# A change to a kernel

A Trainium2 kernel in Tile. Each change is traced through the code before it is run; then its result is given, and at the end why.

## The inputs

From the reference program:

~~~python
kernel_name = 'mk_gnn_preln_d1_gnn_r8_98e71b'
_drawn_inputs = setup_inputs
def setup_inputs(seed: int=0):
    np.random.seed(seed)
    _w = jnp.asarray
    def _rec_inputs():
        import jax
        import jax.numpy as jnp
        _gk = jax.random.key(seed)
        x = -0.0005121 + 1.001 * jax.random.normal(jax.random.fold_in(_gk, 1), (12500, 64), jnp.float32)
        _s = jax.random.randint(jax.random.fold_in(_gk, 2), (100000,), 0, 12500, jnp.int32)
        _d = jax.random.randint(jax.random.fold_in(_gk, 3), (100000,), 0, 12500, jnp.int32)
        _loop = jnp.arange(12500, dtype=jnp.int32)
        src = jnp.concatenate([_s, _d, _loop])
        dst = jnp.concatenate([_d, _s, _loop])
        _o = jnp.argsort(dst, stable=True)
        src = src[_o]
        dst = dst[_o]
        edge_weight1 = jax.random.uniform(jax.random.fold_in(_gk, 12), (212500, 1), jnp.float32, 0.0, 0.999999)
        return (x, src, dst, edge_weight1)
    x, src, dst, edge_weight1 = _rec_inputs()
    def _L0_gnn_setup():
        import jax, jax.numpy as jnp
        import numpy as np
        N_NODES = 6250
        N_EDGES = 100000
        NODE_NF = 64
        HIDDEN_NF = 128
        def _linear_params(key, fan_in, fan_out):
            kw, kb = jax.random.split(key)
            bound = 1.0 / np.sqrt(fan_in)
            W = jax.random.uniform(kw, (fan_in, fan_out), minval=-bound, maxval=bound, dtype=jnp.float32)
            b = jax.random.uniform(kb, (fan_out,), minval=-bound, maxval=bound, dtype=jnp.float32)
            return (W, b)
        key = jax.random.key(seed)
        ks = jax.random.split(key, 8)
        h = jax.random.normal(ks[0], (N_NODES, NODE_NF), dtype=jnp.float32)
        row = jax.random.randint(ks[1], (N_EDGES,), 0, N_NODES)
        col = jax.random.randint(ks[2], (N_EDGES,), 0, N_NODES)
        dist = jax.random.uniform(ks[3], (N_EDGES, 1), dtype=jnp.float32)
        eW1, eb1 = _linear_params(ks[4], 2 * NODE_NF + 1, HIDDEN_NF)
        eW2, eb2 = _linear_params(ks[5], HIDDEN_NF, HIDDEN_NF)
        nW1, nb1 = _linear_params(ks[6], HIDDEN_NF + NODE_NF, HIDDEN_NF)
        nW2, nb2 = _linear_params(ks[7], HIDDEN_NF, NODE_NF)
        return {'h': h, 'row': row, 'col': col, 'dist': dist, 'eW1': eW1, 'eb1': eb1, 'eW2': eW2, 'eb2': eb2, 'nW1': nW1, 'nb1': nb1, 'nW2': nW2, 'nb2': nb2}
    _L0_gnn_all = _L0_gnn_setup()
    _L0_gnn_in = {k: v for k, v in _L0_gnn_all.items() if k in ('eW1', 'eb1', 'eW2', 'eb2', 'nW1', 'nb1', 'nW2', 'nb2')}
    del _L0_gnn_all
    return {'x': x, 'src': src, 'dst': dst, 'edge_weight1': edge_weight1, 'L0_gnn_eW1': _L0_gnn_in['eW1'], 'L0_gnn_eb1': _L0_gnn_in['eb1'], 'L0_gnn_eW2': _L0_gnn_in['eW2'], 'L0_gnn_eb2': _L0_gnn_in['eb2'], 'L0_gnn_nW1': _L0_gnn_in['nW1'], 'L0_gnn_nb1': _L0_gnn_in['nb1'], 'L0_gnn_nW2': _L0_gnn_in['nW2'], 'L0_gnn_nb2': _L0_gnn_in['nb2']}
def setup_inputs(seed=0):
    import zlib
    import numpy as np
    out = dict(_drawn_inputs(seed))
    spreads = {}
    factors = {'edge_weight1': 43.543, 'L0_gnn_eb1': 2.706, 'L0_gnn_nb1': 4.602}
    for name, (base, spread) in spreads.items():
        noise = np.random.default_rng([zlib.crc32(name.encode()), seed]).standard_normal(out[name].shape)
        drawn = base * np.exp(spread * noise) if base else spread * noise
        out[name] = jnp.asarray(drawn.astype(out[name].dtype))
    for name, factor in factors.items():
        out[name] = (out[name] * factor).astype(out[name].dtype)
    return out
~~~

## The kernel

This version passes the check below. Parts that the changes do not touch are left out, as marked.

~~~python
import itertools
from contextlib import ExitStack
import concourse.bass as bass
import concourse.tile as tile
from concourse import mybir
from concourse._compat import with_exitstack
from concourse.masks import make_identity
F32 = mybir.dt.float32
F16 = mybir.dt.float16
BF16 = mybir.dt.bfloat16
I32 = mybir.dt.int32
AF = mybir.ActivationFunctionType
OP = mybir.AluOpType
AX = mybir.AxisListType
PSUM = bass.MemoryType.PSUM
DRAM = bass.MemoryType.DRAM
P = 128
L = 125
WL = 58
STEP = 25
SPAN = 3 * STEP + WL
FEW = 12
HB = 64
BLK = 1024
HALF = BLK // 2
TB = BLK // P
PAIR = 2 * BLK
G = 4
W = 144
EPS = 1e-5
LEVELS = [(1, 18, 0), (1, 32, 0), (2, 58, 32), (2, 79, 96), (2, 101, 96), (2, 123, 96), (2, 145, 96), (2, 165, 128)]
LEVELS += [(1, 184, 0), (1, 194, 32), (1, 202, 96), (1, 208, 128)]
ENDS = [P * sum(n for n, _, _ in LEVELS[: w + 1]) for w in range(len(LEVELS))]
SURE = [end - spare for end, (_, _, spare) in zip(ENDS, LEVELS)]
ROWS = ENDS[-1]
CAP = ROWS // P
FIRST = 4
ZP, ZB = 96, 5
FILL0, FILL_EACH, FILL_LATE = 22, 2, 8
AFTER = mybir.DependencyInfo(mybir.DependencyClass.Sync, mybir.DependencyReason.DATA)
def rows_of(ap, parts):
    return bass.AP(tensor=ap.tensor, offset=ap.offset, ap=[[0, parts], [1, ap.shape[-1]]])
@with_exitstack
def tile_gnn(ctx: ExitStack, tc: tile.TileContext, x, src, dst, ew, eW1, eb1, eW2, eb2, nW1, nb1, nW2, nb2, out):
    nc = tc.nc
    N, D = x.shape
    H = eW2.shape[0]
    E = src.shape[0]
    assert D == 64 and H == P and N % L == 0
    NB = N // L
    assert NB % G == 0 and NB <= P
    NP = -(-E // PAIR)
    LAST = E - (NP - 1) * PAIR
    PAD = PAIR - LAST
    assert LEVELS[-1][1] == -(-E // BLK) and PAD < BLK and PAD % FEW == 0 and (-PAD) % HALF >= FEW
    const = ctx.enter_context(tc.tile_pool(name="const", bufs=1))
    dram = ctx.enter_context(tc.tile_pool(name="dram", bufs=1, space=DRAM))
    q = dram.tile([(NB * CAP + 1) * P, W], F32, name="q")
    zeros = const.tile([ZP, P * G * W // ZP], F32, name="zeros")
# ... lines 60 to 63 left out
        for w, (_, _, spare) in enumerate(LEVELS)
        for r in range(SURE[w], ENDS[w], P)
        for B in range(0, NB // G, ZB)
# ... lines 67 to 69 left out
    def fill(w, B, r):
        part = quads[B : B + ZB, r * G * W : min(r + P, ENDS[w]) * G * W].rearrange("b (r n) -> r b n", r=ZP)
        i = nc.scalar.dma_start(part, zeros[:, None, : part.shape[-1]].to_broadcast(list(part.shape))).ins
        for group in ("rows", "loads"):
            tc.declare_no_dep(i, group=group, reason="rows of ranks that lie before the empty slots")
        tc.add_to_no_dep_group(f"fills{w}", i)
        filled[w].append(i.name)
    def rows16(dma, to, of):
        for part in (slice(0, 112), slice(112, L)):
            dma(to[part], of[part])
    CH = 12
    NE, EARLY = 16, 30
    x_rows = x.rearrange("(l b) d -> l b d", b=NB)
    ident = const.tile([P, P], F32, name="ident")
    make_identity(nc, ident)
    identb = const.tile([P, P], BF16, name="identb")
    nc.vector.tensor_copy(identb, ident)
    part_i = const.tile([P, 1], I32, name="part_i")
    nc.gpsimd.iota(part_i, pattern=[[0, 1]], base=0, channel_multiplier=1)
    part = const.tile([P, 1], F32, name="part")
    nc.vector.tensor_copy(part, part_i)
    part1 = const.tile([P, 1], F32, name="part1")
    nc.vector.tensor_scalar(part1, part, 1.0, None, op0=OP.add)
    nodes_i = const.tile([P, L], I32, name="nodes_i")
    nc.gpsimd.iota(nodes_i, pattern=[[1, L]], base=1, channel_multiplier=0)
    ahead_i = const.tile([P, P], I32, name="ahead_i")
    nc.gpsimd.iota(ahead_i, pattern=[[1, P]], base=0, channel_multiplier=-1)
    early_i = const.tile([P, TB, TB], I32, name="early_i")
    nc.gpsimd.iota(early_i, pattern=[[1, TB], [-1, TB]], base=0, channel_multiplier=0)
    nodes1 = const.tile([P, L], F32, name="nodes1")
    nc.vector.tensor_copy(nodes1, nodes_i)
    w1 = const.tile([P, 2, H], F32, name="w1")
    w1n = const.tile([P, H], F32, name="w1n")
# ... lines 103 to 106 left out
    eb1b = const.tile([P, H], F32, name="eb1b")
    nc.gpsimd.dma_start(eb1b, rows_of(eb1, P))
    w1d = const.tile([P, H], F32, name="w1d")
    nc.gpsimd.dma_start(w1d, rows_of(eW1[2 * D : 2 * D + 1, :], P))
    w2 = const.tile([P, H], F32, name="w2")
    nc.gpsimd.dma_start(w2, eW2)
    w1g = const.tile([P, H], F32, name="w1g")
    nc.gpsimd.dma_start(w1g, nW1[D:, :])
    w2n = const.tile([P, D], F32, name="w2n")
    nc.gpsimd.dma_start(w2n, nW2)
    nb1c = const.tile([P, 1], F32, name="nb1c")
    nc.gpsimd.dma_start(nb1c, bass.AP(tensor=nb1.tensor, offset=nb1.offset, ap=[[1, P], [1, 1]]))
    b2r = const.tile([1, G, H], F32, name="b2r")
    nc.gpsimd.dma_start(b2r, bass.AP(tensor=eb2.tensor, offset=eb2.offset, ap=[[0, 1], [0, G], [1, H]]))
    eb2r = b2r[:, 0, :]
    nb2b = const.tile([P, D], F32, name="nb2b")
    nc.gpsimd.dma_start(nb2b, rows_of(nb2, P))
    same = const.tile([P, 1], F32, name="same")
    plus = const.tile([P, 1], F32, name="plus")
# ... lines 126 to 129 left out
    ones = const.tile([1, P], F32, name="ones")
    nc.vector.memset(ones, 1.0)
    before = const.tile([P, P], BF16, name="before")
    nc.vector.tensor_scalar(before, ahead_i, 0.0, float(G), op0=OP.is_gt, op1=OP.mult)
    every = const.tile([P, P], BF16, name="every")
    nc.vector.memset(every, float(G))
    early = const.tile([P, TB, TB], F32, name="early")
    nc.vector.tensor_scalar(early, early_i, 0.0, float(G), op0=OP.is_gt, op1=OP.mult)
    bad = const.tile([P, 2], F32, name="bad")
    nc.vector.memset(bad, 0.0)
    ta = dram.tile([P * NB, H], F32, name="ta")
    tb = dram.tile([P * NB, H], F32, name="tb")
    dests = dram.tile([NP, 2, 2, HALF], BF16, name="dests")
    tb0 = dram.tile([P * NE, H], F32, name="tb0")
    ta_buckets, tb_buckets = (t.rearrange("(l b) f -> l b f", b=NB) for t in (ta, tb))
    def product(s, hr, ps, tag, to):
        abs_ = []
        for a in range(2):
            half = slice(a * D, (a + 1) * D)
            ab = ps.tile([P, G // 2, H], F32, name="ab", tag=tag)
            for i in range(G // 2):
                nc.tensor.matmul(ab[:, i], hr[half, i, :], w1[half, s, :], start=True, stop=True)
            abs_.append(ab)
        for a in range(2):
            nc.scalar.copy(to.rearrange("l (i a) h -> l a i h", a=2)[:, a], abs_[a])
    hd = dram.tile([P, NB // 2, P], F32, name="hd")
    bkE = const.tile([P, 2 * TB, NP], F32, name="bkE")
    locE = const.tile([P, 2 * TB, NP], F32, name="locE")
    offE = const.tile([P, 2 * TB, NP], F32, name="offE")
    base_i = const.tile([1, NP], I32, name="base_i")
    NW = 3
    wins = [const.tile([P, 2, 2, H], F32, name=f"win{i}") for i in range(NW)]
    for win in wins:
        nc.vector.memset(win, 0.0)
    def extra_rows(dma):
        for win in wins:
            for i, row in enumerate((eW1[2 * D : 2 * D + 1, :], eb1)):
                of = bass.AP(tensor=row.tensor, offset=row.offset, ap=[[0, 1], [0, 2], [1, H]])
                for a in range(2):
                    at = a * HB + WL + i
                    dma(win[at : at + 1, :, a, :], of)
    out_rows = out.rearrange("(l b) d -> l b d", b=NB)
    def nodes_in(B, sb):
        b = B * G
        xr = sb.tile([L, G, D], F32, name="xr")
        rows16(nc.sync.dma_start, xr, x_rows[:, b : b + G, :])
        nc.gpsimd.tensor_tensor(xr, xr, nb2b[:L, None, :].to_broadcast([L, G, D]), op=OP.add)
        hr = sb.tile([P, G // 2, P], F32, name="hrn")
        nc.sync.dma_start(hr, hd[:, b // 2 : b // 2 + G // 2, :])
        return xr, hr
    def nodes(B, xr, hr, ps, sb, tag):
        b = B * G
        zs = sb.tile([P, 2, G // 2, L], F32, name="zs")
        z = [ps.tile([P, G // 2, L], F32, name="z", tag=tag) for _ in range(2)]
        for a in range(2):
            nc.tensor.matmul(z[a], w1g, aggT[:, b + a : b + G : 2, :], start=True, stop=False)
        for a in range(2):
            half = slice(a * D, (a + 1) * D)
            nc.tensor.matmul(z[a], w1n[half, :], hr[half, :, :L], start=False, stop=True)
        for a in range(2):
            nc.scalar.activation(zs[:, a], z[a], AF.Silu, bias=nb1c)
        yield
        o = ps.tile([L, G, D], F32, name="o", tag=tag)
        for t in range(G):
            nc.tensor.matmul(o[:, t, :], zs[:, t % 2, t // 2, :], w2n, start=True, stop=True)
        yield
        os_ = sb.tile([L, G, D], F32, name="os")
        nc.vector.tensor_tensor(os_, o, xr, op=OP.add)
        yield
        rows16(nc.sync.dma_start, out_rows[:, b : b + G, :], os_)
    NQ = 4
    ld = ctx.enter_context(tc.tile_pool(name="ld", bufs=2))
    wk = ctx.enter_context(tc.tile_pool(name="wk", bufs=2))
    cnt = ctx.enter_context(tc.tile_pool(name="cnt", bufs=1))
    qsp = ctx.enter_context(tc.tile_pool(name="qs", bufs=8))
    top = ctx.enter_context(tc.tile_pool(name="to", bufs=4))
    with ExitStack() as work:
        mm = work.enter_context(tc.tile_pool(name="mm", bufs=4, space=PSUM))
        p2p = work.enter_context(tc.tile_pool(name="p2", bufs=2, space=PSUM))
        sgp = work.enter_context(tc.tile_pool(name="sg", bufs=2, space=PSUM))
        work.enter_context(
            tc.manual_schedule(
                engines={mybir.EngineType.PE, mybir.EngineType.DVE, mybir.EngineType.Activation, mybir.EngineType.SP}
            )
        )
        base = cnt.tile([P, NB], F32, name="base")
        nc.vector.memset(base, -1.0)
        full = cnt.tile([P, NB], F32, name="full")
        mine = cnt.tile([P, TB, NB], F32, name="mine")
# ... lines 219 to 221 left out
        def load_rows(s):
            if s < nblocks:
                p, g = s // 2, s % 2
                if g == 0:
                    bc = ld.tile([P, 2, HALF], BF16, name="bc")
# ... lines 227 to 234 left out
        def windows(p):
            table, end = (tb, NB * P) if 2 * p >= EARLY else (tb0, NE * P) if p else (tb0[: G * P], G * P)
            assert 2 * p < EARLY or len(done_b) == NB // G
            at = nc.sync.value_load(base_i[:, p : p + 1], min_val=0, max_val=end - SPAN)
            for a in range(2):
                rows = table[bass.ds(at, SPAN), :]
                of = [[H, WL], [2 * STEP * H, 2], [1, H]]
                of = bass.AP(tensor=rows.tensor, offset=rows.offset + a * STEP * H, ap=of)
                nc.sync.dma_start(wins[p % NW][a * HB : a * HB + WL, :, a, :], of)
        def load(s):
            if s < nblocks:
                p, g = s // 2, s % 2
                if g == 0:
                    if p != 1:
                        windows(p)
                    lists[p][1] = ld.tile([P, 2, HALF], F32, name="pick")
                blk[s] += [wins[p % NW][:, g], lists[p][1][:, g]]
            if s:
                load_rows(s + 1)
# ... lines 254 to 268 left out
        def count(s):
            if s < nblocks:
# ... lines 271 to 274 left out
                oh = wk.tile([P, TB, NB], BF16, name="oh")
# ... lines 276 to 281 left out
                each = wk.tile([P, NB], BF16, name="each")
# ... lines 283 to 297 left out
            if limits:
                u = wk.tile([P, NB], F32, name="u")
                v = wk.tile([P, 1], F32, name="v")
# ... lines 301 to 308 left out
            here = mm.tile([P, 2, NB], F32, name="here", tag="mm")
            nc.tensor.matmul(here[:, 0], before, each, start=True, stop=True)
            nc.tensor.matmul(here[:, 1], every, each, start=True, stop=True)
            if g == 0:
# ... lines 313 to 315 left out
                eq = wk.tile(wide, F32, name="eq")
# ... lines 317 to 320 left out
                pre = wk.tile([P, 2 * TB], F32, name="pre")
# ... lines 322 to 327 left out
            rank = wk.tile([P, TB], F32, name="rank")
            nc.vector.tensor_reduce(rank, mine, AX.X, OP.add)
            to = top.tile([P, TB], I32, name="to")
# ... lines 331 to 335 left out
        def send(s):
            p, g = s // 2, s % 2
            assert p in scaled
            _, win, pick, to = blk.pop(s)
            n = min(BLK, E - s * BLK)
            nt = -(-n // P)
            yield
            two = [2 if G + t < nt else 1 for t in range(min(G, nt))]
            qps = [mm.tile([P, 2, 2, H], F32, name="qp", tag="mm") for _ in range(2)]
            for t, k in enumerate(two):
                nc.tensor.matmul(
                    qps[t // 2][:, t % 2, :k], pick[:, t * P : (t + 1) * P], win[:, :k], start=True, stop=True
                )
            parts = []
            for i, qp in enumerate(qps):
                qs = qsp.tile([P, 2, 2, W], F32, name="qs")
                mine = [(t, k) for t, k in enumerate(two) if t // 2 == i]
                same = [(slice(0, 2), 2)] if mine == [(2 * i, 2), (2 * i + 1, 2)] else [
                    (slice(t % 2, t % 2 + 1), k) for t, k in mine
                ]
                for ts, k in same:
                    nc.scalar.copy(qs[:, ts, :k, :H], qp[:, ts, :k, :])
                parts.append((i, same, qs))
            for i, same, qs in parts:
                places = locE[:, g * TB : (g + 1) * TB, p].rearrange("p (a i t) -> p i t a", a=2, i=2)
                for ts, k in same:
                    at = places[:, i, ts, :k]
                    nc.scalar.copy(qs[:, ts, :k, H:], at[:, :, :, None].to_broadcast(list(at.shape) + [W - H]))
                for a in range(2):
                    for t in range(2 * i, 2 * i + 2):
                        j = a * G + t
                        if j >= nt:
                            continue
                        k = min(P, n - j * P)
                        ins = nc.gpsimd.indirect_dma_start(
                            out=q[:],
                            out_offset=bass.IndirectOffsetOnAxis(ap=to[:k, j : j + 1], axis=0),
                            in_=qs[:k, t % 2, a, :],
                            in_offset=None,
                        ).ins
                        tc.declare_no_dep(ins, group="rows", reason="each edge has a row of its own")
                        tc.declare_no_dep(ins, group="loads", reason="loaded ranks were full before")
                        for w in filled:
                            if s < ready_at[w]:
                                tc.declare_no_dep(ins, group=f"fills{w}", reason="ranks before the empty slots")
                            for zeroed in filled[w] if s >= ready_at[w] else []:
                                tc.add_manual_dep(ins, zeroed, AFTER)
                        tc.add_to_no_dep_group("rows", ins)
                        tc.add_to_no_dep_group(f"rows{needed[s]}", ins)
                        last_rows[s] = ins
                yield
        last_rows = {}
        def send_all(s0, s1):
            for s in range(s0, s1):
                load(s + 2)
                i, rest = divmod(s - FILL0, FILL_EACH)
                if rest == 0 and 0 <= i < len(fills):
                    fill(*fills[i])
                for j, _ in enumerate(itertools.zip_longest(send(s), count(s + 1))):
                    pending[needed[s]] -= j == PIECES - 1
                    yield
        batches = [(w, B, n) for w, (n, _, _) in enumerate(LEVELS) for B in range(NB // G)]
        steps = [(w, B, n, g) for w, B, n in batches for g in range(n)]
        PIECES = 1 + TB // G
        pending = [needed.count(w) for w in range(len(LEVELS))]
        batch, st = {}, {}
        most = max(n for _, _, n in batches)
        def fetch(i):
            if i >= len(batches):
                return
            c, B, n = batches[i]
            assert not any(pending[: c + 1])
            while B not in done_a:
                next(feed)
            at = B * G * ROWS + G * (ENDS[c] - n * P)
            qt = ld2.tile([P, G * most, W], F32, name="qt")
            ins = nc.sync.dma_start(
                qt[:, : G * n, :].rearrange("p j w -> p (j w)"),
                q[at : at + G * n * P, :].rearrange("(p j) w -> p (j w)", p=P),
            ).ins
            for later in range(c + 1, len(LEVELS)):
                tc.declare_no_dep(ins, group=f"rows{later}", reason="these ranks were full before")
            tc.add_manual_dep(ins, last_rows[LEVELS[c][1] - 1].name, AFTER)
            tc.add_to_no_dep_group("loads", ins)
            a = ld2.tile([P, G, H], F32, name="a")
            nc.sync.dma_start(a, ta_buckets[:, B * G : B * G + G])
            batch[c, B] = [qt, a, None]
            if c == len(LEVELS) - 1:
                node_in[B] = nodes_in(B, ndp[0])
        def of(k):
            c, B, n, g = steps[k]
            return batch[c, B], [((g * G + t) % n * G + (g * G + t) // n, (g * G + t) // n) for t in range(G)]
        def s_lr(k):
            (qt, _, _), tiles = of(k)
            loc = qt.rearrange("p j w -> p (j w)").bitcast(BF16)
            lr = mm.tile([P, G, P], F32, name="lr", tag="mm")
            for t, (j, _) in enumerate(tiles):
                at = 2 * (j * W + H) + 1
                nc.tensor.matmul(lr[:L, t, :], loc[:, at : at + 1].to_broadcast([P, L]), identb, start=True, stop=True)
            st[k] = {"lr": lr}
        def s_one_t(k):
            oneT = wk.tile([L, G, P], F32, name="oneT")
            nc.vector.tensor_scalar(oneT, st[k].pop("lr")[:L], part1[:L, :], None, op0=OP.is_equal)
            st[k]["oneT"] = oneT
        def s_pt(k):
            (qt, a, _), tiles = of(k)
            oneT = st[k].pop("oneT")
            pt = mm.tile([P, G, P], F32, name="pt", tag="mm")
            for t, (j, _) in enumerate(tiles):
                nc.tensor.matmul(
                    pt[:, t, :], qt[:, j, :H], ident, is_transpose=True, start=t == 0, stop=False, skip_group_check=True
                )
            for b, same in itertools.groupby(range(G), lambda t: tiles[t][1]):
                same = list(same)
                cols = slice(same[0], same[-1] + 1)
                nc.tensor.matmul(
                    pt[:, cols, :], a[:L, b, :], oneT[:, cols, :], start=False, stop=True, skip_group_check=True
                )
            e1 = wk.tile([P, G, P], F32, name="e1")
            nc.scalar.activation(e1, pt, AF.Silu)
            st[k]["e1"] = e1
        def s_one(k):
            (qt, _, _), tiles = of(k)
            c, B, n, g = steps[k]
            wide = [P, G // n, n, L]
            loc = qt[:, : G * n, H : H + 1].rearrange("p (j b) w -> p b j w", b=G)
            one = wk.tile([P, G, L], F32, name="one")
            nc.vector.tensor_tensor(
                one.rearrange("p (b j) l -> p b j l", j=n),
                nodes1[:, None, None, :].to_broadcast(wide),
                loc[:, tiles[0][1] : tiles[0][1] + G // n].to_broadcast(wide),
                op=OP.is_equal,
            )
            st[k]["one"] = one
            if g == n - 1:
                fetch(c * (NB // G) + B + NQ)
        def s_bias(k):
            p2 = p2p.tile([P, G, H], F32, name="p2")
            nc.scalar.copy(p2, b2f)
            st[k]["p2"] = p2
        def s_p2(k):
            e1, p2 = st[k].pop("e1"), st[k].pop("p2")
            for t in range(G):
                nc.tensor.matmul(
                    p2[:, t, :], e1[:, t, :], w2, start=False, stop=t == G - 1, skip_group_check=True
                )
            e2 = wk.tile([P, G, H], F32, name="e2")
            nc.scalar.activation(e2, p2, AF.Silu)
            st[k]["e2"] = e2
        def s_seg(k):
            c, B, n, g = steps[k]
            item, tiles = of(k)
            if g == 0:
                item[2] = sgp.tile([P, G, L], F32, name="seg")
            e2, one = st[k].pop("e2"), st[k].pop("one")
            for t, (j, b) in enumerate(tiles):
                nc.tensor.matmul(item[2][:, b, :], e2[:, t, :], one[:, t, :], start=j < G, stop=j >= G * (n - 1))
        def s_add(k):
            c, B, n, g = steps[k]
            if g < n - 1:
                return
            v = aggT[:, B * G : B * G + G, :]
            seg = batch.pop((c, B))[2]
            if c == 0:
                nc.vector.tensor_copy(v, seg)
            else:
                nc.vector.tensor_tensor(v, v, seg, op=OP.add)
            if c == len(LEVELS) - 1:
                tails.append(nodes(B, *node_in.pop(B), mm, ndp[1], "mm"))
        tails, node_in = [], {}
        turn = [
            (s_pt, 1), (s_add, -2), (s_one_t, 2), None, (s_bias, 1), (s_p2, 0), (s_one, 0), None, (s_seg, -1), None, (s_lr, 3), None,
        ]
        hooks = sum(1 for s in turn if s is None)
        def norm(xs, n):
            xs = xs[:, :n, :]
            wide = [P, n, D]
            mean = fp.tile([P, NE], F32, name="mean")[:, :n]
            nc.vector.tensor_reduce(mean, xs, AX.X, OP.add)
            nc.vector.tensor_scalar(mean, mean, 1.0 / D, None, op0=OP.mult)
            cen = fp1.tile([P, NE, D], F32, name="cen")[:, :n]
# ... lines 517 to 519 left out
            var = fp.tile([P, NE], F32, name="var")[:, :n]
# ... lines 521 to 527 left out
        def turned(xs, g):
            ht = mm.tile([P, G // 2, P], F32, name="ht", tag="mm")
            for i in range(G // 2):
                nc.tensor.transpose(
                    ht[:, i, :], xs[:, g + 2 * i : g + 2 * i + 2, :].rearrange("p j d -> p (j d)"), ident
                )
            hr = fp.tile([P, G // 2, P], F32, name="hr")
            nc.scalar.copy(hr, ht)
            return hr
        def first_rows(g):
            hr = turned(x0, g)
            yield
            got = fp.tile([P, G, H], F32, name="got")
            product(1, hr, mm, "mm", got)
            yield
            nc.scalar.dma_start(tb0.rearrange("(j p) f -> p j f", p=P)[:, g : g + G, :], got)
            yield
        def loaded(b0, n, xs):
            for part_ in (slice(0, 112), slice(112, L)):
                nc.sync.dma_start(xs[part_, :n, :], x_rows[part_, b0 : b0 + n, :])
            yield
        def normed(b0, n, xs):
            yield from norm(xs, n)
            yield
            ready.add(b0)
        def products(b0, g, xs):
# ... lines 554 to 557 left out
            rows_a = fp.tile([P, G, H], F32, name="rows_a")
# ... lines 559 to 563 left out
            got = fp.tile([P, G, H], F32, name="got")
# ... lines 565 to 569 left out
        def turns(todo, width):
            todo, doing = [x if type(x) is tuple else (None, x) for x in todo], []
            while todo or doing:
                if todo and len(doing) < width and (todo[0][0] is None or todo[0][0] in ready):
                    doing.append(todo.pop(0)[1])
                for d in list(doing):
                    if next(d, 0) == 0:
                        doing.remove(d)
                    else:
                        yield
        def destinations():
            lim = lp.tile([NP, 1], F32, name="lim")
            nc.vector.tensor_scalar(lim, part[:NP], EARLY / 2 - 0.5, float((NB - NE) * P), op0=OP.is_gt, op1=OP.mult)
            nc.vector.tensor_scalar(lim, lim, float(NE * P - SPAN), None, op0=OP.add)
            few = lp.tile([NP, 1], F32, name="few")
# ... lines 585 to 600 left out
            lot = mm.tile([1, NP], F32, name="lot", tag="mm")
# ... lines 602 to 604 left out
        def by_edges():
            for k0 in range(0, 2 * TB, 4):
                tr = mm.tile([P, 4, NP], F32, name="tr", tag="mm")
                for k in range(4):
                    nc.tensor.transpose(tr[:, k, :], sf[:, (k0 + k) * P : (k0 + k + 1) * P], ident[:NP, :NP])
                nc.scalar.add(srcE[:, k0 : k0 + 4, :], tr, float(NB + 1))
                yield
        def sources(p0, p1):
# ... lines 613 to 620 left out
            if p1 == NP:
                end = (nblocks - 1) % 2 * TB
                nt, k = divmod(E - (nblocks - 1) * BLK, P)
                over = lp.tile([P, 1], F32, name="over")
# ... lines 625 to 629 left out
        def scale(p0, p1):
            v = bkE[:, :, p0:p1]
            q4 = lp.tile([P, 2 * TB, p1 - p0], F32, name="q4", tag=f"q4{p0}")
            nc.vector.tensor_scalar(q4, v, 0.5 - G / 2 - 1.0, 1.0 / G, op0=OP.add, op1=OP.mult)
            nc.vector.tensor_scalar(q4, q4, float(3 * 2**22), None, op0=OP.add)
            yield
            nc.vector.tensor_scalar(q4, q4, -float(3 * 2**22), None, op0=OP.add)
            nc.vector.scalar_tensor_tensor(offE[:, :, p0:p1], q4, float(ROWS * G - G), v, op0=OP.mult, op1=OP.add)
            scaled.update(range(p0, p1))
        def checks():
            ends = lp.tile([NP, 2, 4], F32, name="ends")
            for i, (op, sign, limit) in enumerate(((OP.max, 1.0, WL - 0.5), (OP.min, -1.0, 0.5))):
                nc.vector.tensor_reduce(ends[:, i, :], fv, AX.X, op)
                nc.vector.tensor_tensor(ends[:, i, :], ends[:, i, :], lo, op=OP.subtract)
                nc.vector.tensor_scalar(ends[:, i, :], ends[:, i, :], sign, limit, op0=OP.mult, op1=OP.is_gt)
                yield
            nc.vector.tensor_reduce(bad[:NP, 0:1], ends.rearrange("p i g -> p (i g)"), AX.X, OP.max)
            yield
        def groups():
            starts = list(range(0, NB, CH))
            size = lambda b0: min(CH, NB - b0)
            of = [(b0, size(b0), xss[i % len(xss)]) for i, b0 in enumerate(starts)]
            todo = [loaded(*of[0]), loaded(*of[1]), normed(*of[0])]
            for i, b0 in enumerate(starts):
                if i + 2 < len(starts):
                    todo.append((b0, loaded(*of[i + 2])))
                todo += [(b0, products(b0, g, of[i][2])) for g in range(0, size(b0), G)]
                if i + 1 < len(starts):
                    todo.insert(len(todo) - size(b0) // G + 1, normed(*of[i + 1]))
            return todo
        done_a, done_b, ready, scaled = [], [], set(), set()
        feeding = ExitStack()
        fp = feeding.enter_context(tc.tile_pool(name="fp", bufs=3, side="right"))
        fp1 = feeding.enter_context(tc.tile_pool(name="fp1", bufs=1, side="right"))
        xss = [fp1.tile([P, CH, D], F32, name=f"xs{i}") for i in range(3)]
        for xs in xss:
            nc.gpsimd.memset(xs, 0.0)
        with tc.tile_pool(name="lists", bufs=1, side="right") as lp:
            x0 = lp.tile([P, NE, D], F32, name="x0")
            x0_rows = x[: NE * P, :].rearrange("(j p) d -> p j d", p=P)
            nc.sync.dma_start(x0[:, :G, :], x0_rows[:, :G, :])
            srcR = lp.tile([NP, PAIR], I32, name="srcR")
            dstR = lp.tile([NP, PAIR], I32, name="dstR")
            f, sf = (lp.tile([NP, PAIR], F32, name=n) for n in ("f", "sf"))
            srcE = lp.tile([P, 2 * TB, NP], F32, name="srcE")
            fv = f.rearrange("p (g e) -> p g e", e=HALF)
            lo = lp.tile([NP, 4], F32, name="lo")
            rowsD = lp.tile([NP, 2, 2, HALF], BF16, name="rowsD")
# ... lines 678 to 721 left out
            for _ in sending:
                for _ in range(4):
                    next(feed, None)
        aggp = ctx.enter_context(tc.tile_pool(name="aggp", bufs=1))
        aggT = aggp.tile([P, NB, L], F32, name="aggT")
        b2f = aggp.tile([P, G, H], F32, name="b2f")
        for _ in range(2):
            p2 = p2p.tile([P, G, H], F32, name="p2")
            nc.tensor.matmul(p2, ones, b2r, start=True, stop=True)
            nc.scalar.copy(b2f, p2)
        ld2 = work.enter_context(tc.tile_pool(name="ld2", bufs=NQ))
        ndp = []
        pieces = send_all(2 * FIRST, nblocks)
        LEAD = 3 * PIECES
        total = PIECES * (nblocks - 2 * FIRST)
        goal_of = lambda w: min(PIECES * (LEVELS[w][1] - 2 * FIRST) + LEAD, total)
        for done in range(1, goal_of(0) + 1):
            next(pieces)
            for _ in range(3):
                next(feed, None)
        for i in range(NQ):
            fetch(i)
        first = -3
        marks = [(0, goal_of(0))]
        for w in range(1, len(LEVELS)):
            start = w * (NB // G) - NQ
            by = sum(x[2] for x in batches[: start + 1]) - 2
            marks.append((hooks * (by - first), goal_of(w)))
        at = 0
        for k in range(first, len(steps) + 2):
            for s in turn:
                if s is None:
                    while len(marks) > 1 and at >= marks[1][0]:
                        marks.pop(0)
                    if len(marks) > 1:
                        (t0, n0), (t1, n1) = marks[:2]
                        goal = n0 + (n1 - n0) * (at + 1 - t0) / (t1 - t0)
                        while done + 1 <= goal + 0.001:
                            next(pieces, None)
                            done += 1
                    at += 1
                    for _ in range(2):
                        if not ndp and next(feed, 0) == 0:
                            feeding.close()
                            for name, bufs in (("nd_in", NQ + 2), ("nd", 2)):
                                ndp.append(work.enter_context(tc.tile_pool(name=name, bufs=bufs, side="right")))
                    if tails and next(tails[0], 0) == 0:
                        tails.pop(0)
                else:
                    f, ahead = s
                    if 0 <= k + ahead < len(steps):
                        f(k + ahead)
        for t in tails:
            for _ in t:
                pass
    flag_i = const.tile([1, 1], I32, name="flag_i")
    with tc.tile_pool(name="fl", bufs=1) as fl, tc.tile_pool(name="flp", bufs=1, space=PSUM) as flp:
        fp = flp.tile([1, P], F32, name="fp")
        s = fl.tile([P, 1], F32, name="s")
        nc.vector.tensor_tensor(s, bad[:, 0:1], bad[:, 1:2], op=OP.add)
        nc.tensor.transpose(fp, s, ident)
        m = fl.tile([1, 1], F32, name="m")
# ... lines 784 to 786 left out
    with tc.If(flag > 0):
        general_sums(tc, N, E, NB, H, src, dst, ew, ta, tb, aggT, w1d, eb1b, w2, ident, ones, eb2r, part)
        with tc.tile_pool(name="fin", bufs=2) as fin, tc.tile_pool(name="fps", bufs=4, space=PSUM) as fps:
# ... lines 790 to 792 left out
def general_sums(tc, N, E, NB, H, src, dst, ew, ta, tb, aggT, w1d, eb1b, w2, ident, ones, eb2r, part):
    nc = tc.nc
    NR = -(-(N + P) // P)
    ET = E // P
    with ExitStack() as ctx:
        gd = ctx.enter_context(tc.tile_pool(name="gd", bufs=1, space=DRAM))
        gc = ctx.enter_context(tc.tile_pool(name="gc", bufs=1))
        gw = ctx.enter_context(tc.tile_pool(name="gw", bufs=1))
        gp = ctx.enter_context(tc.tile_pool(name="gp", bufs=1, space=PSUM))
        sums = gd.tile([NR * P, H], F32, name="sums")
        zero = gc.tile([P, H], F32, name="zero")
# ... lines 804 to 807 left out
        diff = gc.tile([P, P], I32, name="diff")
        nc.gpsimd.iota(diff, pattern=[[1, P]], base=0, channel_multiplier=-1)
        before = gc.tile([P, P], F32, name="before")
        nc.vector.tensor_scalar(before, diff, 0.0, None, op0=OP.is_lt)
        spare = gc.tile([P, 1], F32, name="spare")
        nc.vector.tensor_scalar(spare, part, float(N), None, op0=OP.add)
        def tile_of(at, n):
            col = lambda v: v[bass.ds(at, n)].rearrange("(p o) -> p o", o=1)
            si = gw.tile([P, 1], I32, name="si")
            nc.sync.dma_start(si[:n], col(src))
            di = gw.tile([P, 1], I32, name="di")
            nc.sync.dma_start(di[:n], col(dst))
            w = gw.tile([P, 1], F32, name="w")
            nc.sync.dma_start(w[:n], ew[bass.ds(at, n), :])
            pre = gw.tile([P, H], F32, name="gpre")
            nc.vector.tensor_scalar(pre[:n], w1d[:n], w[:n], None, op0=OP.mult)
            nc.vector.tensor_tensor(pre[:n], pre[:n], eb1b[:n], op=OP.add)
            for k, (idx, table) in enumerate(((si, ta[:]), (di, tb[:]))):
                got = gw.tile([P, H], F32, name=f"got{k}")
# ... lines 827 to 833 left out
            sf = gw.tile([P, 1], F32, name="gsf")
            nc.vector.tensor_copy(sf[:n], si[:n])
            srow = gp.tile([P, P], F32, name="srow")
            nc.tensor.transpose(srow[:n, :n], sf[:n].to_broadcast([n, n]), ident[:n, :n])
            same = gw.tile([P, P], F32, name="same")
            nc.vector.tensor_tensor(same[:n, :n], srow[:n, :n], sf[:n].to_broadcast([n, n]), op=OP.is_equal)
            scr = gw.tile([P, P], F32, name="scr")
            nc.vector.tensor_tensor(scr[:n, :n], same[:n, :n], before[:n, :n], op=OP.mult)
            off = gw.tile([P, 1], F32, name="off")
            nc.vector.tensor_reduce(off[:n], scr[:n, :n], AX.X, OP.max)
            to = gw.tile([P, 1], F32, name="gto")
            nc.vector.tensor_tensor(to[:n], spare[:n], sf[:n], op=OP.subtract)
            nc.vector.tensor_tensor(to[:n], to[:n], off[:n], op=OP.mult)
            ti = gw.tile([P, 1], I32, name="gti")
            nc.vector.tensor_tensor(ti[:n], to[:n], sf[:n], op=OP.add)
            pt = gp.tile([P, P], F32, name="gpt")
            nc.tensor.transpose(pt[:, :n], pre[:n], ident[:n, :n])
            e1 = gw.tile([P, P], F32, name="ge1")
            nc.scalar.activation(e1[:, :n], pt[:, :n], AF.Silu)
            p2 = gp.tile([P, H], F32, name="gp2")
            nc.tensor.matmul(p2[:n], ones[:, :n], eb2r, start=True, stop=False)
            nc.tensor.matmul(p2[:n], e1[:, :n], w2, start=False, stop=True)
            e2 = gw.tile([P, H], F32, name="ge2")
            nc.scalar.activation(e2[:n], p2[:n], AF.Silu)
            ps = gp.tile([P, H], F32, name="gps")
            nc.tensor.matmul(ps[:n], same[:n, :n], e2[:n], start=True, stop=True)
            add = gw.tile([P, H], F32, name="gadd")
# ... lines 861 to 872 left out
        for b in range(NB):
            sb = gw.tile([L, H], F32, name="sb")
            nc.sync.dma_start(sb, sums[: NB * L, :].rearrange("(l b) d -> l b d", b=NB)[:, b, :])
            tp = gp.tile([P, L], F32, name="tp")
            nc.tensor.transpose(tp, sb, ident[:L, :L])
            nc.scalar.copy(aggT[:, b, :], tp)
_INS = [
# ... lines 880 to 882 left out
_OUTS = [((12500, 64), "float32")]
def kernel(**inputs):
# ... lines 885 to 891 left out
    for name in _INS:
        a = _np.ascontiguousarray(inputs[name])
        arrays[f"in_{name}_dram"] = a
        args.append(nc.dram_tensor(f"in_{name}_dram", a.shape, _mybir.dt.from_np(a.dtype), kind="ExternalInput").ap())
    for i, (shape, dtype) in enumerate(_OUTS):
        dt = _mybir.dt.from_np(_np.dtype(dtype))
        args.append(nc.dram_tensor(f"out_{i}_dram", shape, dt, kind="ExternalOutput").ap())
# ... lines 899 to 903 left out
~~~

## The check

Each version is built for the chip and then run in the instruction-level simulator with its race detector on. The run must end, and the outputs must be finite and agree with the reference within bounds. A version can fail by a data race, a semaphore race, a deadlock, NaN or inf, wrong values, a read of memory that it has not written, or a refusal by the build. The simulator fills memory that was never written with NaN and refuses most reads of bytes that still belong to an earlier tile. Tile gives a tile its slot at its first write; tiles of one tag take their slots in the order in which the code first writes them, while other ready work may be reordered; a deadlock over slots is found when the kernel is built.

## Change 1, to the kernel above

~~~diff
--- before.py
+++ after.py
@@ -29,8 +29,8 @@
 W = 144
 EPS = 1e-5
 LEVELS = [(1, 18, 0), (1, 32, 0), (2, 58, 32), (2, 79, 96), (2, 101, 96), (2, 123, 96), (2, 145, 96), (2, 165, 128)]
-LEVELS += [(1, 184, 0), (1, 194, 32), (1, 202, 96), (1, 208, 128)]
-ENDS = [P * sum(n for n, _, _ in LEVELS[: w + 1]) for w in range(len(LEVELS))]
+LEVELS += [(1, 184, 0), (1, 194, 32), (1, 202, 96), (0.5, 205, 64), (0.5, 208, 64)]
+ENDS = [int(P * sum(n for n, _, _ in LEVELS[: w + 1])) for w in range(len(LEVELS))]
 SURE = [end - spare for end, (_, _, spare) in zip(ENDS, LEVELS)]
 ROWS = ENDS[-1]
 CAP = ROWS // P
@@ -197,7 +197,7 @@
         nc.vector.tensor_tensor(os_, o, xr, op=OP.add)
         yield
         rows16(nc.sync.dma_start, out_rows[:, b : b + G, :], os_)
-    NQ = 4
+    NQ, NH = 4, 3
     ld = ctx.enter_context(tc.tile_pool(name="ld", bufs=2))
     wk = ctx.enter_context(tc.tile_pool(name="wk", bufs=2))
     cnt = ctx.enter_context(tc.tile_pool(name="cnt", bufs=1))
@@ -394,36 +394,57 @@
                 for j, _ in enumerate(itertools.zip_longest(send(s), count(s + 1))):
                     pending[needed[s]] -= j == PIECES - 1
                     yield
-        batches = [(w, B, n) for w, (n, _, _) in enumerate(LEVELS) for B in range(NB // G)]
-        steps = [(w, B, n, g) for w, B, n in batches for g in range(n)]
+        batches = []
+        for w, (n, _, _) in enumerate(LEVELS):
+            m = 2 if n < 1 else 1
+            batches += [(w, B, n, min(m, NB // G - B)) for B in range(0, NB // G, m)]
+        number = {(w, B): i for i, (w, B, _, _) in enumerate(batches)}
+        steps = [(w, B, n, g) for w, B, n, _ in batches for g in range(max(1, n))]
         PIECES = 1 + TB // G
         pending = [needed.count(w) for w in range(len(LEVELS))]
         batch, st = {}, {}
-        most = max(n for _, _, n in batches)
+        most = max(n for _, _, n, _ in batches)
         def fetch(i):
             if i >= len(batches):
                 return
-            c, B, n = batches[i]
+            c, B, n, m = batches[i]
             assert not any(pending[: c + 1])
-            while B not in done_a:
+            while any(b not in done_a for b in range(B, B + m)):
                 next(feed)
-            at = B * G * ROWS + G * (ENDS[c] - n * P)
             qt = ld2.tile([P, G * most, W], F32, name="qt")
-            ins = nc.sync.dma_start(
-                qt[:, : G * n, :].rearrange("p j w -> p (j w)"),
-                q[at : at + G * n * P, :].rearrange("(p j) w -> p (j w)", p=P),
-            ).ins
+            rows = G * int(n * P)
+            for b in range(B, B + m):
+                at = b * G * ROWS + G * ENDS[c] - rows
+                if n < 1:
+                    for h in range(2):
+                        part_ = q[at : at + rows, :].rearrange("(r h j) w -> r h (j w)", h=2, j=2)[:, h, :]
+                        to = qt[h * HB : (h + 1) * HB, 2 * (b - B) : 2 * (b - B) + 2, :]
+                        load_ready(c, nc.sync.dma_start(to.rearrange("p j w -> p (j w)"), part_).ins)
+                else:
+                    to = qt[:, : G * n, :].rearrange("p j w -> p (j w)")
+                    load_ready(c, nc.sync.dma_start(to, q[at : at + rows, :].rearrange("(p j) w -> p (j w)", p=P)).ins)
+            a = (ld2 if m == 1 else ld3[0]).tile([P, m * G, H], F32, name=f"a{m}")
+            nc.sync.dma_start(a, ta_buckets[:, B * G : (B + m) * G])
+            batch[c, B] = [qt, a, None]
+        fetched = [0, number[len(LEVELS) - 1, 0]]
+        def fetch_to(i):
+            while fetched[0] < len(batches) and fetched[0] <= i + (NQ if batches[fetched[0]][3] == 1 else NH):
+                fetch(fetched[0])
+                fetched[0] += 1
+            while fetched[1] < min(fetched[0], i + NH - 1):
+                _, B, _, m = batches[fetched[1]]
+                for b in range(B, B + m):
+                    node_in[b] = nodes_in(b, ndp[0])
+                fetched[1] += 1
+        def load_ready(c, ins):
             for later in range(c + 1, len(LEVELS)):
                 tc.declare_no_dep(ins, group=f"rows{later}", reason="these ranks were full before")
             tc.add_manual_dep(ins, last_rows[LEVELS[c][1] - 1].name, AFTER)
             tc.add_to_no_dep_group("loads", ins)
-            a = ld2.tile([P, G, H], F32, name="a")
-            nc.sync.dma_start(a, ta_buckets[:, B * G : B * G + G])
-            batch[c, B] = [qt, a, None]
-            if c == len(LEVELS) - 1:
-                node_in[B] = nodes_in(B, ndp[0])
         def of(k):
             c, B, n, g = steps[k]
+            if n < 1:
+                return batch[c, B], [(t, None) for t in range(2 * batches[number[c, B]][3])]
             return batch[c, B], [((g * G + t) % n * G + (g * G + t) // n, (g * G + t) // n) for t in range(G)]
         def s_lr(k):
             (qt, _, _), tiles = of(k)
@@ -435,7 +456,8 @@
             st[k] = {"lr": lr}
         def s_one_t(k):
             oneT = wk.tile([L, G, P], F32, name="oneT")
-            nc.vector.tensor_scalar(oneT, st[k].pop("lr")[:L], part1[:L, :], None, op0=OP.is_equal)
+            nt = len(of(k)[1])
+            nc.vector.tensor_scalar(oneT[:, :nt], st[k].pop("lr")[:L, :nt], part1[:L, :], None, op0=OP.is_equal)
             st[k]["oneT"] = oneT
         def s_pt(k):
             (qt, a, _), tiles = of(k)
@@ -445,63 +467,88 @@
                 nc.tensor.matmul(
                     pt[:, t, :], qt[:, j, :H], ident, is_transpose=True, start=t == 0, stop=False, skip_group_check=True
                 )
-            for b, same in itertools.groupby(range(G), lambda t: tiles[t][1]):
+            nt = len(tiles)
+            for t, h in itertools.product(range(nt), range(2)) if steps[k][2] < 1 else ():
+                cols = slice(h * HB, (h + 1) * HB)
+                b = t // 2 * G + 2 * h + t % 2
+                nc.tensor.matmul(
+                    pt[:, t, cols], a[:L, b, :], oneT[:, t, cols], start=False, stop=True, skip_group_check=True
+                )
+            for b, same in itertools.groupby(range(G), lambda t: tiles[t][1]) if steps[k][2] >= 1 else ():
                 same = list(same)
                 cols = slice(same[0], same[-1] + 1)
                 nc.tensor.matmul(
                     pt[:, cols, :], a[:L, b, :], oneT[:, cols, :], start=False, stop=True, skip_group_check=True
                 )
             e1 = wk.tile([P, G, P], F32, name="e1")
-            nc.scalar.activation(e1, pt, AF.Silu)
+            nc.scalar.activation(e1[:, :nt], pt[:, :nt], AF.Silu)
             st[k]["e1"] = e1
         def s_one(k):
             (qt, _, _), tiles = of(k)
             c, B, n, g = steps[k]
+            one = wk.tile([P, G, L], F32, name="one")
+            st[k]["one"] = one
+            if n < 1:
+                nt = len(tiles)
+                nc.vector.tensor_tensor(
+                    one[:, :nt],
+                    nodes1[:, None, :].to_broadcast([P, nt, L]),
+                    qt[:, :nt, H : H + 1].to_broadcast([P, nt, L]),
+                    op=OP.is_equal,
+                )
+                fetch_to(number[c, B])
+                return
             wide = [P, G // n, n, L]
             loc = qt[:, : G * n, H : H + 1].rearrange("p (j b) w -> p b j w", b=G)
-            one = wk.tile([P, G, L], F32, name="one")
             nc.vector.tensor_tensor(
                 one.rearrange("p (b j) l -> p b j l", j=n),
                 nodes1[:, None, None, :].to_broadcast(wide),
                 loc[:, tiles[0][1] : tiles[0][1] + G // n].to_broadcast(wide),
                 op=OP.is_equal,
             )
-            st[k]["one"] = one
             if g == n - 1:
-                fetch(c * (NB // G) + B + NQ)
+                fetch_to(number[c, B])
         def s_bias(k):
             p2 = p2p.tile([P, G, H], F32, name="p2")
             nc.scalar.copy(p2, b2f)
             st[k]["p2"] = p2
         def s_p2(k):
             e1, p2 = st[k].pop("e1"), st[k].pop("p2")
-            for t in range(G):
+            nt = len(of(k)[1])
+            for t in range(nt):
                 nc.tensor.matmul(
-                    p2[:, t, :], e1[:, t, :], w2, start=False, stop=t == G - 1, skip_group_check=True
+                    p2[:, t, :], e1[:, t, :], w2, start=False, stop=t == nt - 1, skip_group_check=True
                 )
             e2 = wk.tile([P, G, H], F32, name="e2")
-            nc.scalar.activation(e2, p2, AF.Silu)
+            nc.scalar.activation(e2[:, :nt], p2[:, :nt], AF.Silu)
             st[k]["e2"] = e2
         def s_seg(k):
             c, B, n, g = steps[k]
             item, tiles = of(k)
             if g == 0:
-                item[2] = sgp.tile([P, G, L], F32, name="seg")
+                item[2] = [sgp.tile([P, G, L], F32, name="seg") for _ in range(batches[number[c, B]][3])]
             e2, one = st[k].pop("e2"), st[k].pop("one")
+            for t, h in itertools.product(range(len(tiles)), range(2)) if n < 1 else ():
+                rows = slice(h * HB, (h + 1) * HB)
+                nc.tensor.matmul(
+                    item[2][t // 2][:, 2 * h + t % 2, :], e2[rows, t, :], one[rows, t, :], start=True, stop=True
+                )
+            if n < 1:
+                return
             for t, (j, b) in enumerate(tiles):
-                nc.tensor.matmul(item[2][:, b, :], e2[:, t, :], one[:, t, :], start=j < G, stop=j >= G * (n - 1))
+                nc.tensor.matmul(item[2][0][:, b, :], e2[:, t, :], one[:, t, :], start=j < G, stop=j >= G * (n - 1))
         def s_add(k):
             c, B, n, g = steps[k]
             if g < n - 1:
                 return
-            v = aggT[:, B * G : B * G + G, :]
-            seg = batch.pop((c, B))[2]
-            if c == 0:
-                nc.vector.tensor_copy(v, seg)
-            else:
-                nc.vector.tensor_tensor(v, v, seg, op=OP.add)
-            if c == len(LEVELS) - 1:
-                tails.append(nodes(B, *node_in.pop(B), mm, ndp[1], "mm"))
+            for b, seg in enumerate(batch.pop((c, B))[2], B):
+                v = aggT[:, b * G : b * G + G, :]
+                if c == 0:
+                    nc.vector.tensor_copy(v, seg)
+                else:
+                    nc.vector.tensor_tensor(v, v, seg, op=OP.add)
+                if c == len(LEVELS) - 1:
+                    tails.append(nodes(b, *node_in.pop(b), mm, ndp[1], "mm"))
         tails, node_in = [], {}
         turn = [
             (s_pt, 1), (s_add, -2), (s_one_t, 2), None, (s_bias, 1), (s_p2, 0), (s_one, 0), None, (s_seg, -1), None, (s_lr, 3), None,
@@ -730,7 +777,7 @@
             nc.tensor.matmul(p2, ones, b2r, start=True, stop=True)
             nc.scalar.copy(b2f, p2)
         ld2 = work.enter_context(tc.tile_pool(name="ld2", bufs=NQ))
-        ndp = []
+        ndp, ld3 = [], []
         pieces = send_all(2 * FIRST, nblocks)
         LEAD = 3 * PIECES
         total = PIECES * (nblocks - 2 * FIRST)
@@ -739,13 +786,12 @@
             next(pieces)
             for _ in range(3):
                 next(feed, None)
-        for i in range(NQ):
-            fetch(i)
+        fetch_to(-1)
         first = -3
         marks = [(0, goal_of(0))]
         for w in range(1, len(LEVELS)):
-            start = w * (NB // G) - NQ
-            by = sum(x[2] for x in batches[: start + 1]) - 2
+            start = number[w, 0] - NQ
+            by = sum(max(1, x[2]) for x in batches[: start + 1]) - 2
             marks.append((hooks * (by - first), goal_of(w)))
         at = 0
         for k in range(first, len(steps) + 2):
@@ -763,10 +809,12 @@
                     for _ in range(2):
                         if not ndp and next(feed, 0) == 0:
                             feeding.close()
-                            for name, bufs in (("nd_in", NQ + 2), ("nd", 2)):
+                            for name, bufs in (("nd_in", 2 * NH + 2), ("nd", 2)):
                                 ndp.append(work.enter_context(tc.tile_pool(name=name, bufs=bufs, side="right")))
-                    if tails and next(tails[0], 0) == 0:
-                        tails.pop(0)
+                            ld3.append(work.enter_context(tc.tile_pool(name="ld3", bufs=NH, side="right")))
+                    for _ in range(min(2, len(tails))):
+                        if tails and next(tails[0], 0) == 0:
+                            tails.pop(0)
                 else:
                     f, ahead = s
                     if 0 <= k + ahead < len(steps):
~~~

### Trace

1. The hunks, in order.
- LEVELS: the last level (1, 208, 128) becomes (0.5, 205, 64) and (0.5, 208, 64). ENDS is cast to int. This touches SURE, ROWS, CAP, `fill`.
- `NQ, NH = 4, 3`.
- `batches` gains m, the groups per batch (2 at half levels). `number` is new. `steps` uses `range(max(1, n))`.
- `fetch`: qt is loaded in 64-partition halves. `a` gets tag a1 in ld2 or a2 in ld3 (bufs 3). `fetch_to` and `load_ready` are new, and `nodes_in` moves.
- `of`, `s_one_t`, `s_pt`, `s_one`, `s_p2`: work on nt tiles, with half-column matmuls into pt (tag mm).
- `s_seg`: m seg tiles from sgp (bufs 2), with matmuls on row halves 0:64 and 64:128.
- `s_add`: loops over m segs and appends m tails.
- Driver: `fetch_to(-1)`, marks, nd_in bufs 8, ld3, two tail steps per hook.

2. Constants. NB = 100, so there are 25 groups. The sum of n is 2 + 12 + 3 + 1 = 18, as before, so ROWS = 2304 and CAP = 18. ENDS[11] = 2240 and ENDS[12] = 2304. SURE[11] = 2176 and SURE[12] = 2240. `max(1, 0.5)` is the int 1 and `most` is 2. A half level has 13 batches, B = 0, 2, …, 22 with m = 2 and B = 24 with m = 1. The lines of count that use the limits, and `needed`, `ready_at` and `fills`, are left out.

3. `fill` for half levels. For w = 11 the range is `range(2176, 2240, 128)`, a single r, with end `min(r + P, ENDS[w])` = 2240. That is 64·4·144 = 36864 elements, and 36864/96 = 384 ≤ 768 columns of `zeros`. Fills per group batch were 0+0+1+1+1+1+1+1+0+1+1+1 = 9 and are now 10, which makes 50 fills. Block s = 22 + 2i reaches i = 49 at s = 120, which is below 208, so all 50 are issued on the printed formula. The opening lines of `fills` are not printed.

4. Loads in `fetch`. For c = 11, rows = 4·64 = 256 and at = b·9216 + 8960 − 256. A q row is rank·4 + bucket. `(r h j)` with h = 2, j = 2 gives r = rank (64 values) and bucket = 2h + j. So partitions h·64 + r, tile 2(b−B) + j, hold bucket 2h + j of group b. In `s_pt`, `b = t // 2 * G + 2 * h + t % 2` indexes `a` as group t//2, bucket 2h + j, which matches. For m = 2, tiles 0..3 are all written. For B = 24, tiles 0..1 are written, nt = 2, and every reader is cut to `:nt`. `s_lr` writes only the tiles in `tiles`, and `s_one_t` reads `[:L, :nt]`. No unwritten byte is read here.

5. `s_pt` accumulation. The first transpose has `start=t == 0`, which clears the bits of pt's bank on all four quadrants. The fp32 transposes then set the bits on their columns; the Trainium skill, PSUM — Partial Sum Buffer, states that an fp32 transpose sets them. The half-column matmuls use partitions 0:125 for both operands, one row tile, and add with `start=False`. Each column receives exactly one addition.

6. `s_p2`. p2 relies on bits that stay set, since no `start=True` matmul touches the p2p banks after the two seeding matmuls, which cover all 512 columns. With nt = 2 the bits of the other columns are untouched. `s_bias` writes the whole tile, so the bias seed survives.

7. `s_seg` at a half level. The question is whether two TensorE writes from different row tiles meet in one bank. The line is `nc.tensor.matmul(item[2][t // 2][:, 2 * h + t % 2, :], e2[rows, t, :], one[rows, t, :], start=True, stop=True)` with `rows = slice(h * HB, (h + 1) * HB)`. The order from `itertools.product` runs as follows.
- (t=0, h=0): seg[0][:, 0], operands at partitions 0:64.
- (0, 1): seg[0][:, 2], operands at partitions 64:128.
- (1, 0): seg[0][:, 1], rows 0:64.
- (1, 1): seg[0][:, 3], rows 64:128.
- t = 2, 3 repeat this on seg[1].
seg is [128, 4, 125] fp32, 2000 bytes, one bank. Every output spans M = 128 partitions, all four quadrants. The operands' start partition sets the row tile, so neighbours on TensorE alternate between row tiles 0 and 64 while writing the same bank and quadrants, with 125 columns each. The Trainium skill, PSUM — Partial Sum Buffer, says that different row tiles may not access one bank at the same time, that software must synchronise them, and that such writes raised the collision error at four or more fp32 columns. Matmuls complete in program order, but those on distinct row groups overlap in time, so order does not separate them. Tile gives two TensorE instructions queue order only, so no data dependency adds a wait. No `add_manual_dep` stands between them. By contrast, `product` allocates one `ab` tile per half. The conflict is open in every half-level batch, first at (11, 0).

8. seg values and slots. Each matmul has `start=True` on its own columns and nothing accumulates, so cleared bits cost nothing. For slots, turn k runs s_add(k−2) before s_seg(k−1). At the first half step k0, s_seg(k0) runs in turn k0+1, after s_add(k0−1) has read the previous seg in that same turn, so both slots are released. Later steps follow the same pattern, and bufs 2 suffices.

9. Slots of qt and a2. Half batches are fetched NH = 3 ahead. `fetch_to(i)` in s_one(i) writes qt(i+3), which reuses the slot of qt(i−1), whose last reader s_one(i−1) is already emitted. a2(i+3) needs the slot of a2(i), read by s_pt(i) in the turn before. s_lr(k+3) ends turn k, after s_one(k) has fetched batch k+3, so the dictionary lookup succeeds. Batch (11, 24) has m = 1 and is fetched when its index ≤ i + 4. At i = idx−4 the loop first fetches idx−1 = i+3 and then idx = i+4, which takes the qt slot of i, last read by the s_one just emitted. No cycle forms. The marks use `number[w, 0] - NQ`, which is earlier than the fetch needs, so the `pending` assert holds.

10. Node inputs. fetched[1] < i + 2 loads node inputs up to batch i+1. s_add(k−2) pops entries fetched earlier. In turn k, batches k−2 to k+1 are live, 8 groups against 8 slots. Each tail takes 4 `next` calls. Hooks give at most min(2, len(tails)) calls each, up to 8 per turn for two new tails, and fewer when one tail is left. A small backlog of tails is therefore possible. If nodes_in(k+1) in s_one(k) needs the xr slot of batch k−3 while that batch's second tail has not emitted its store, the sync queue could still proceed, provided the `os_` add that reads xr does not wait on later sync work. This is a possible slot deadlock and is not shown to be certain.

11. Space. ld3 adds 3·4096 = 12 KiB per partition, and nd_in grows by 2·2 KiB. Both are opened after `feeding.close()`. The total is not formed here.

12. Weighing. Indices, shapes and written bytes close in steps 3 to 6, and the slot counts close in steps 8 and 9. A build failure over space or over nd_in slots would come first but is only possible. The row-tile writes into one seg bank in step 7 are certain on every schedule, with no line that orders them. The forecast is a PSUM bank conflict, reported as a data race at the first half-level `s_seg`.

Verdict before the run: it fails with a data race (chance of passing: 17 in 100).

### Result

The version failed with a data race.

~~~text
PsumBankConflict: PSUM bank conflict (core 0): PE WRITE(seg_28817) and the earlier PE WRITE(seg_28817) both use PSUM bank 7, partitions 0-31, and nothing orders them: the earlier instruction is PE instruction #11634 and engine PE is only synchronized with PE instructions through #11605. PSUM collision: two Tensor Engine matmuls from different row tiles (stationary operands at SBUF partitions 0 and 64, tiling mode 64x128) write the same PSUM bank quadrant (partitions 0-127 and 0-127) without ordering. The PE array runs different row tiles of one tiling mode concurrently; on trn2 this is NRT error 1004 (PSUM_COLLISION) at 4 or more fp32 columns per matmul and silently wrong sums at 1-2 columns.
Prior Instruction I-28819 :  PE Matmult wait:S[Activation_49]>=2285 out=[dt.float32@seg_28817_set:[[500, 128], [1, 125]]] in=[dt.float32@one_28763_set:[[500, 64], [1, 125]], dt.float32@e2_28761_set:[[512, 64], [1, 128]]] start_tensor_calc=True stop_tensor_calc=True tile_size=(64, 128) tile_position=(0, 0) 
Current Instruction I-28820 :  PE Matmult out=[dt.float32@seg_28817_set+250:[[500, 128], [1, 125]]] in=[dt.float32@one_28763_set+32000:[[500, 64], [1, 125]], dt.float32@e2_28761_set+32768:[[512, 64], [1, 128]]] start_tensor_calc=True stop_tensor_calc=True tile_size=(64, 128) tile_position=(64, 0) 
~~~

## Trying a fix

Step 7 found this: I-28819 at tile position (0, 0) and I-28820 at (64, 0) are its first two writes, both into seg_28817 in bank 7. Each half h needs its own bank; two `seg` tiles indexed by h, with column t, fit the two `sgp` slots.

~~~diff
--- before.py
+++ after.py
@@ -527,10 +527,10 @@
             item, tiles = of(k)
             if g == 0:
-                item[2] = [sgp.tile([P, G, L], F32, name="seg") for _ in range(batches[number[c, B]][3])]
+                item[2] = [sgp.tile([P, G, L], F32, name="seg") for _ in range(2 if n < 1 else 1)]
             e2, one = st[k].pop("e2"), st[k].pop("one")
             for t, h in itertools.product(range(len(tiles)), range(2)) if n < 1 else ():
                 rows = slice(h * HB, (h + 1) * HB)
                 nc.tensor.matmul(
-                    item[2][t // 2][:, 2 * h + t % 2, :], e2[rows, t, :], one[rows, t, :], start=True, stop=True
+                    item[2][h][:, t, :], e2[rows, t, :], one[rows, t, :], start=True, stop=True
                 )
             if n < 1:
@@ -542,10 +542,15 @@
             if g < n - 1:
                 return
-            for b, seg in enumerate(batch.pop((c, B))[2], B):
-                v = aggT[:, b * G : b * G + G, :]
-                if c == 0:
-                    nc.vector.tensor_copy(v, seg)
-                else:
-                    nc.vector.tensor_tensor(v, v, seg, op=OP.add)
+            segs = batch.pop((c, B))[2]
+            each_ = G // len(segs)
+            for b in range(B, B + batches[number[c, B]][3]):
+                for h, seg in enumerate(segs):
+                    to = b * G + h * each_
+                    v = aggT[:, to : to + each_, :]
+                    got = seg[:, (b - B) * each_ : (b - B + 1) * each_, :]
+                    if c == 0:
+                        nc.vector.tensor_copy(v, got)
+                    else:
+                        nc.vector.tensor_tensor(v, v, got, op=OP.add)
                 if c == len(LEVELS) - 1:
                     tails.append(nodes(b, *node_in.pop(b), mm, ndp[1], "mm"))
~~~

Each `seg` bank is now written from one row tile, and `s_add` sends column 2(b − B) + j of `segs[h]` to bucket 2h + j of group b. PSUM stays at two `sgp` slots, both released before the next batch writes. Batch (w, 24) uses two columns per tile, all that is read. Values of the half levels and the left-out limit lines were hidden by the early stop; they are the main risk, and a pass is likely. Chance of passing: 82 in 100.

The patched version passed the check.

The pass confirms the regrouped `seg` columns and `s_add` mapping, and the half-level values that the early stop had hidden; the patched version was not run on a chip. It cures the fault: the row halves write separate live tiles, with no wait added. Both slots and the whole change are kept, but a full half-level batch now takes four vector adds instead of two. No run tested the remaining hunks one by one.

## Why change 1 failed

The rule is in the Trainium skill, PSUM — Partial Sum Buffer: different row tiles may not access one bank at once, and software must order them. At 125 columns a chip would raise the collision error too (not run).

The passing kernel's `s_seg` matmuls used operands on all 128 partitions, so a single row tile wrote seg.

The trace in hindsight. The forecast before the run was right, and step 7 decided it by running the `itertools.product` order with the operands' start partitions. Step 3 rested on the partly left-out `fills` lines, step 9 on the left-out `needed`. The failing version was built and ran as far as the conflict, and the patched version, which leaves those pools and `fetch_to` unchanged, ran to the end. That settles the nd_in slot deadlock doubted in step 10 and the space doubt of step 11.

To carry over. When a change splits a matmul's contraction into partition halves, list consecutive TensorE matmuls with their operand start partitions and output tiles. Two row tiles of one tiling mode that write one PSUM bank on the same quadrants can collide even on disjoint columns, unless a wait or an explicit drain orders them.
